# A change to a kernel

A Trainium2 kernel in Tile for eight cores. Each change is traced through the code before it is run; then its result is given, and at the end why.

## The inputs

From the reference program:

~~~python
kernel_name = 'mk_xattn_ffn_d1_seqx_r4_e00080'
~~~

The reference program's inputs, by name, type and shape, before any split over the cores:

~~~text
x: bfloat16 [16, 256, 512]
ctx_2048: bfloat16 [16, 256, 512]
L0_xattn_ssm_kernel: bfloat16 [32, 512]
L0_xattn_D: bfloat16 [32]
L0_ffn_gate_w: bfloat16 [512, 8]
L0_ffn_w_gate: bfloat16 [8, 512, 352]
L0_ffn_w_up: bfloat16 [8, 512, 352]
L0_ffn_w_down: bfloat16 [8, 352, 512]
L0_ffn_sw_gate: bfloat16 [512, 704]
L0_ffn_sw_up: bfloat16 [512, 704]
L0_ffn_sw_down: bfloat16 [704, 512]
~~~

## The kernel

This version passes the check below.

~~~python
import concourse.bass as bass
import concourse.tile as tile
from concourse import mybir
from concourse.libnrt import PhysicalAddress, get_dma_mask_from_physical, logical_to_physical_core_id
from concourse.masks import make_identity
BF = mybir.dt.bfloat16
F32 = mybir.dt.float32
I32 = mybir.dt.int32
U32 = mybir.dt.uint32
ACT = mybir.ActivationFunctionType
OP = mybir.AluOpType
AX = mybir.AxisListType
ET = mybir.EngineType
AXES = ("core_a", "core_b", "hbm")
EPS = 1e-5
def input_shard_spec():
    return {
        "x": (None, AXES, None),
        "ctx_2048": (None, AXES, None),
        "L0_xattn_ssm_kernel": (AXES, None),
        "L0_xattn_D": (AXES,),
    }
def with_ap(ap, dims, extra=0):
    return bass.AP(ap.tensor, ap.offset + extra, [list(ap.ap[0])] + [list(d) for d in dims])
def kernel(tc, ins, outs):
    nc = tc.nc
    x, ctx = ins["x"], ins["ctx_2048"]
    kern, Dv = ins["L0_xattn_ssm_kernel"], ins["L0_xattn_D"]
    gw = ins["L0_ffn_gate_w"]
    wg, wu, wd = ins["L0_ffn_w_gate"], ins["L0_ffn_w_up"], ins["L0_ffn_w_down"]
    sg, su, sd = ins["L0_ffn_sw_gate"], ins["L0_ffn_sw_up"], ins["L0_ffn_sw_down"]
    out = outs[0]
    import contextlib
    with contextlib.ExitStack() as es:
        P = es.enter_context(tc.sbuf_pool(name="persist", bufs=1))
        W = es.enter_context(tc.sbuf_pool(name="weights", bufs=1))
        dram = es.enter_context(tc.tile_pool(name="dram", bufs=1, space=bass.MemoryType.DRAM))
        C = 104
        xt = [P.tile([128, 512], BF, name=f"xt{h}") for h in range(4)]
        ct = [P.tile([128, 512], BF, name=f"ct{h}") for h in range(4)]
        kpad = dram.tile([4, 640], BF, name="kpad")
        zt = P.tile([4, 128], BF, name="zt")
        nc.vector.memset(zt[:], 0.0)
        zw = P.tile([128, 128], BF, name="zw")
        nc.vector.memset(zw[:], 0.0)
        H = P.tile([128, 4, 512], BF, name="H")
        dcol = P.tile([128, 4], BF, name="dcol")
        def load(eng, dst, src, h):
            eng.dma_start(out=dst[h][:], in_=src[:, h * 8:(h + 1) * 8, :].rearrange("b j l -> j b l"))
        nc.sync.dma_start(out=kpad[:, 128:640], in_=kern[:, :])
        nc.scalar.dma_start(out=kpad[:, 0:128], in_=zt[:])
        load(nc.sync, ct, ctx, 0)
        nc.sync.dma_start(out=dcol[:], in_=bass.AP(Dv[:].tensor, Dv[:].offset, [[0, 128], [1, 4]]))
        k0 = kpad[0:1, 128:640]
        load(nc.sync, xt, x, 0)
        load(nc.sync, ct, ctx, 1)
        mhalf = P.tile([128, 1], F32, name="mhalf")
        nc.vector.memset(mhalf[:], -0.5)
        warm = P.tile([128, 1], F32, name="warm")
        nc.scalar.activation(out=warm[:], in_=mhalf[:], func=ACT.Silu)
        nc.scalar.dma_start(out=H[:, 0, :], in_=bass.AP(k0.tensor, k0.offset - 127, [[1, 128], [1, 512]]))
        nc.scalar.dma_start(out=H[:, 1:4, :], in_=bass.AP(k0.tensor, k0.offset + 640 - 127, [[1, 128], [640, 3], [1, 512]]))
        load(nc.sync, xt, x, 1)
        for h in (2, 3):
            load(nc.sync, ct, ctx, h)
            load(nc.sync, xt, x, h)
        ident = P.tile([128, 128], BF, name="ident")
        make_identity(nc, ident[:])
        anti = P.tile([128, 128], BF, name="anti")
        nc.gpsimd.memset(anti[:], 0.0)
        nc.gpsimd.affine_select(out=anti[:], in_=anti[:], pattern=[[1, 128]], compare_op=OP.not_equal,
                                fill=1.0, base=-127, channel_multiplier=1)
        dcolf = P.tile([128, 4], F32, name="dcolf")
        nc.vector.tensor_copy(dcolf[:], dcol[:])
        dd = P.tile([128, 4, 128], BF, name="dd")
        def mkdd(h):
            (nc.gpsimd if h >= 2 else nc.vector).tensor_scalar(out=dd[:, h, :], in0=ident[:], scalar1=dcolf[:, h:h + 1], scalar2=None, op0=OP.mult)
        Yd = [dram.tile([512, 512], BF, name=f"Yd{g}") for g in range(2)]
        xnD = dram.tile([256, 512], BF, name="xnD")
        gws = W.tile([128, 4, 8], BF, name="gws")
        nc.sync.dma_start(out=gws[:], in_=gw[:, :].rearrange("(k p) e -> p k e", p=128))
        sgw = W.tile([128, 4, 704], BF, name="sgw")
        suw = W.tile([128, 4, 704], BF, name="suw")
        sdw = W.tile([128, 6, 512], BF, name="sdw")
        nc.sync.dma_start(out=sgw[:], in_=sg[:, :].rearrange("(k p) f -> p k f", p=128))
        nc.sync.dma_start(out=suw[:], in_=su[:, :].rearrange("(k p) f -> p k f", p=128))
        nc.sync.dma_start(out=sdw[:, 0:5, :], in_=sd[0:640, :].rearrange("(k p) f -> p k f", p=128))
        nc.sync.dma_start(out=sdw[0:64, 5, :], in_=sd[640:704, :])
        wgs, wus, wds, wdt = [], [], [], []
        WG = W.tile([128, 8, 4, 352], BF, name="WG")
        WU = W.tile([128, 8, 4, 352], BF, name="WU")
        WD = W.tile([128, 8, 3, 512], BF, name="WD")
        for e in range(8):
            nc.sync.dma_start(out=WG[:, e], in_=wg[e].rearrange("(k p) f -> p k f", p=128))
            nc.sync.dma_start(out=WU[:, e], in_=wu[e].rearrange("(k p) f -> p k f", p=128))
            nc.sync.dma_start(out=WD[:, e, 0:2, :], in_=wd[e][0:256, :].rearrange("(k p) f -> p k f", p=128))
            nc.sync.dma_start(out=WD[32:128, e, 2, :], in_=wd[e][256:352, :])
            wgs.append(WG[:, e]); wus.append(WU[:, e]); wds.append(WD[:, e])
        for g in range(2):
            nc.sync.dma_start(out=Yd[g][:, :].rearrange("(p a) f -> p (a f)", p=128), in_=with_ap(zw[:], [[0, 16], [1, 128]]))
        iotaf = P.tile([128, 256], F32, name="iotaf")
        nc.gpsimd.iota(iotaf[:], pattern=[[1, 256]], base=0, channel_multiplier=0, allow_small_or_imprecise_dtypes=True)
        iota0 = P.tile([128, 256], BF, name="iota0")
        iota1 = P.tile([128, C], BF, name="iota1")
        pcol = P.tile([128, 1], F32, name="pcol")
        nc.gpsimd.iota(pcol[:], pattern=[[0, 1]], base=0, channel_multiplier=1, allow_small_or_imprecise_dtypes=True)
        ones = P.tile([128, 128], BF, name="ones")
        nc.vector.memset(ones[:], 1.0)
        tri = P.tile([128, 128], BF, name="tri")
        nc.gpsimd.affine_select(out=tri[:], in_=ones[:], pattern=[[1, 128]], compare_op=OP.is_gt,
                                fill=0.0, base=0, channel_multiplier=-1)
        io8 = P.tile([128, 2, 8], F32, name="io8")
        nc.gpsimd.iota(io8[:], pattern=[[0, 2], [1, 8]], base=0, channel_multiplier=0, allow_small_or_imprecise_dtypes=True)
        ebase = P.tile([128, 2, 8], F32, name="ebase")
        nc.vector.memset(ebase[:], 2.718281828459045)
        Rm = []
        for g in range(2):
            r = P.tile([128, 2, 8, 6], BF, name=f"Rm{g}")
            nc.vector.memset(r[:, :, :, 3:4], 1.0)
            for h in range(2):
                nc.vector.memset(r[:, h, :, 1:2], 128.0 * h)
            Rm.append(r)
        stat = P.tile([128, 8, 6], F32, name="stat")
        mv = P.tile([128, 8, 2], F32, name="mv")
        ve = P.tile([128, 8, 1], F32, name="ve")
        rstd = P.tile([128, 8, 1], F32, name="rstd")
        nmr = P.tile([128, 8, 1], F32, name="nmr")
        def ln_a(i, src):
            nc.vector.bn_stats(out=stat[:, i, :], in_=src)
            nc.vector.bn_aggr(out=mv[:, i, :], in_=stat[:, i, :])
            nc.vector.tensor_scalar(out=ve[:, i, :], in0=mv[:, i, 1:2], scalar1=EPS, scalar2=None, op0=OP.add)
            nc.gpsimd.tensor_tensor(out=rstd[:, i, :], in0=ve[:, i, :], in1=mhalf[:], op=OP.pow)
        def ln_b(i, src, dst):
            nc.vector.tensor_scalar(out=dst, in0=src, scalar1=mv[:, i, 0:1], scalar2=rstd[:, i, :],
                                    op0=OP.subtract, op1=OP.mult)
        x2 = [P.tile([128, 512], F32, name=f"x2_{h}") for h in range(4)]
        xn = [P.tile([128, 512], BF, name=f"xn{h}") for h in range(4)]
        xnT = [P.tile([128, 4, 256], BF, name=f"xnT{g}") for g in range(2)]
        fin = [P.tile([128, 512], BF, name=f"fin{h}") for h in range(4)]
        comb = [P.tile([128, 2, 8], F32, name=f"comb{g}") for g in range(2)]
        combo = [P.tile([128, 2, 8], F32, name=f"combo{g}") for g in range(2)]
        posm = [P.tile([128, 2, 8], F32, name=f"posm{g}") for g in range(2)]
        flag = P.tile([128, 2], F32, name="flag")
        flagi = P.tile([128, 1], I32, name="flagi")
        ps = es.enter_context(tc.psum_pool(name="ps", bufs=6))
        pacc = es.enter_context(tc.psum_pool(name="pacc", bufs=2))
        F = es.enter_context(tc.sbuf_pool(name="ffn", bufs=2))
        aes = contextlib.ExitStack()
        A = aes.enter_context(tc.sbuf_pool(name="att", bufs=2))
        def hi6(m):
            return 64 if m == 5 else 128
        def bank(name="bank"):
            return ps.tile([128, 512], F32, name="bank", tag="bank")
        def bankT():
            return ps.tile([128, 1024], BF, name="bankT", tag="bank")
        G = [P.tile([128, 512], BF, name=f"G{h}") for h in range(4)]
        kTs, qTs, kvs, Ys = {}, {}, {}, {}
        def toep(h):
            gp = bank()
            nc.tensor.matmul(gp[:, 0:128], lhsT=ident[:], rhs=dd[:, h, :], start=True, stop=False)
            nc.tensor.matmul(gp[:, 0:128], lhsT=anti[:], rhs=H[:, h, 0:128], start=False, stop=True)
            nc.tensor.matmul(gp[:, 128:512], lhsT=anti[:], rhs=H[:, h, 128:512], start=True, stop=True)
            if h == 0:
                nc.scalar.copy(out=G[h][:, 0:128], in_=gp[:, 0:128])
                nc.scalar.copy(out=G[h][:, 128:512], in_=gp[:, 128:512])
            else:
                nc.scalar.copy(out=G[h][:], in_=gp[:])
        def wrapT(src, dst, dve=False):
            tp = bankT()[:, 0:512].rearrange("p (l a b) -> p l a b", l=4, a=8)
            for l in range(4):
                nc.tensor.transpose(tp[:, l].rearrange("p a b -> p (a b)"), src[:, l * 128:(l + 1) * 128], ident[:])
            if dve:
                nc.vector.tensor_copy(dst[:, :, 0:8, :], tp)
            else:
                nc.scalar.copy(out=dst[:, :, 0:8, :], in_=tp)
        def wr(dst):
            nc.vector.tensor_copy(dst[:, :, 8:12, :], dst[:, :, 0:4, :])
        qn = {}
        def tk(h):
            kTs[h] = A.tile([128, 4, 12, 16], BF, name="kT", bufs=3)
            wrapT(ct[h][:], kTs[h], dve=(h == 0))
        def qa(h):
            ln_a(h, xt[h][:])
        def qb(h):
            qn[h] = A.tile([128, 512], BF, name="q")
            ln_b(h, xt[h][:], qn[h][:])
        def tq(h):
            qTs[h] = A.tile([128, 4, 12, 16], BF, name="qT", bufs=3)
            wrapT(qn[h][:], qTs[h])
        def kvf(h, parts=1):
            kv = kvs[h] = A.tile([128, 4, 5, 128], BF, name="kv", bufs=3)
            kb = kTs[h][:]
            n = 4 // parts
            for i in range(parts):
                nc.vector.tensor_tensor(
                    out=kv[:, i * n:(i + 1) * n], in0=with_ap(kb, [[192, n], [0, 5], [1, 128]], extra=i * n * 192),
                    in1=with_ap(kb, [[192, n], [16, 5], [1, 128]], extra=i * n * 192), op=OP.mult)
        Bs = {}
        def conv(h, lts, later=None, last=3):
            kv = kvs[h]
            if lts[0] == 0:
                Ys[h] = A.tile([128, 4, 5, 128], BF, name="Y")
                Bs[h] = bank()
            Y = Ys[h]
            Bv = Bs[h][:].rearrange("p (l f) -> p l f", l=4)
            for lt in lts:
                Aps = bank()
                for mt in range(lt + 1):
                    d = lt - mt
                    lw = G[h][:, d * 128:(d + 1) * 128]
                    nc.tensor.matmul(Aps[:], lhsT=lw, rhs=kv[:, mt, 0:4, :], start=(mt == 0), stop=(mt == lt))
                    nc.tensor.matmul(Bv[:, lt, 0:64], lhsT=lw, rhs=kv[:, mt, 4, 0:64], start=(mt == 0), stop=(mt == lt))
                cp = [(Y[:, lt, 0:4, :].rearrange("p a b -> p (a b)"), Aps[:])]
                if lt == last:
                    cp.append((Y[:, :, 4, 0:64], Bv[:, :, 0:64]))
                for (dst, src) in cp:
                    if later is None:
                        nc.scalar.copy(out=dst, in_=src)
                    else:
                        later.append((dst, src))
        Zs, Os = {}, {}
        def zA(h):
            qT, Y = qTs[h], Ys[h]
            Zp = A.tile([128, 4, 5, 128], BF, name="Zp")
            nc.vector.tensor_tensor(out=Zp[:, :, 0:4, :], in0=with_ap(qT[:], [[192, 4], [16, 4], [1, 128]]), in1=Y[:, :, 0:4, :], op=OP.mult)
            nc.vector.tensor_tensor(out=Zp[:, :, 4, :].rearrange("p l (r f) -> p l r f", r=2),
                                    in0=with_ap(qT[:], [[192, 4], [64, 2], [1, 64]], extra=64),
                                    in1=with_ap(Y[:], [[640, 4], [0, 2], [1, 64]], extra=512), op=OP.mult)
            Zs[h] = [Zp, None]
        def zB(h):
            qT, Y = qTs[h], Ys[h]
            Zn = A.tile([128, 4, 3, 8, 16], BF, name="Zn")
            Yv = Y[:].rearrange("p l d (j b) -> p l d j b", b=16)
            for d in (1, 2, 3):
                nc.vector.tensor_tensor(out=Zn[:, :, d - 1, d:8, :], in0=qT[:, :, 0:8 - d, :], in1=Yv[:, :, d, 0:8 - d, :], op=OP.mult)
                nc.vector.tensor_tensor(out=Zn[:, :, d - 1, 0:d, :], in0=qT[:, :, 8 - d:8, :], in1=Yv[:, :, d, 8 - d:8, :], op=OP.mult)
            Zs[h][1] = Zn
        def o(h):
            Zp, Zn = Zs[h]
            O = Os[h] = pacc.tile([128, 512], F32, name="acc") if h < 3 else bank()
            for lt in range(4):
                if h < 2:
                    nc.tensor.matmul(O[:, lt * 128:(lt + 1) * 128], lhsT=ident[:], rhs=xt[h][:, lt * 128:(lt + 1) * 128], start=True, stop=False)
                for e in range(8):
                    lw = Zp[:, lt, e, :] if e < 5 else Zn[:, lt, e - 5].rearrange("p a b -> p (a b)")
                    nc.tensor.matmul(O[:, lt * 128:(lt + 1) * 128], lhsT=lw, rhs=ident[:], start=(e == 0 and h >= 2), stop=(e == 7))
        def fx(h):
            i = 4 + h
            if h >= 2:
                nc.vector.tensor_tensor(out=x2[h][:], in0=Os[h][:], in1=xt[h][:], op=OP.add)
            ln_a(i, (x2 if h >= 2 else Os)[h][:])
            nc.gpsimd.tensor_scalar(out=nmr[:, i, :], in0=rstd[:, i, :], scalar1=mv[:, i, 0:1], scalar2=-1.0, op0=OP.mult, op1=OP.mult)
        def xnf(h):
            i = 4 + h
            nc.scalar.activation(out=xn[h][:], in_=(x2 if h >= 2 else Os)[h][:], func=ACT.Identity, scale=rstd[:, i, :], bias=nmr[:, i, :])
        def xT(h):
            tp = bankT()[:, 0:512].rearrange("p (l a) -> p l a", l=4)
            for l in range(4):
                nc.tensor.transpose(tp[:, l], xn[h][:, l * 128:(l + 1) * 128], ident[:])
            nc.scalar.copy(out=xnT[h // 2][:, :, (h % 2) * 128:(h % 2 + 1) * 128], in_=tp)
        idw = {}
        ixs = {}
        idg = P.tile([128, 8, 1], I32, name="idg")
        p4096 = P.tile([128, 1], F32, name="p4096")
        Ss = {}
        R = [dict() for _ in range(2)]
        def logits(g):
            rp = R[g]["rp"] = bank()
            lg = rp[:, 0:16].rearrange("p (h e) -> p h e", h=2)
            for h in range(2):
                for k in range(4):
                    nc.tensor.matmul(lg[:, h, :], lhsT=xnT[g][:, k, h * 128:(h + 1) * 128], rhs=gws[:, k, :], start=(k == 0), stop=(k == 3))
        def rtop(g):
            lg = R[g]["rp"][:, 0:16].rearrange("p (h e) -> p h e", h=2)
            ls = F.tile([128, 2, 8], F32, name="ls")
            nc.vector.tensor_copy(ls[:], lg)
            mx = R[g]["mx"] = F.tile([128, 2, 8], F32, name="mx")
            mi = F.tile([128, 2, 8], U32, name="mi")
            for h in range(2):
                nc.vector.max(out=mx[:, h, :], in_=ls[:, h, :])
            ex = R[g]["ex"] = F.tile([128, 2, 8], F32, name="ex")
            nc.vector.tensor_tensor(out=ex[:], in0=mx[:], in1=mx[:, :, 0:1].to_broadcast([128, 2, 8]), op=OP.subtract)
            nc.gpsimd.tensor_tensor(out=ex[:], in0=ebase[:], in1=ex[:], op=OP.pow)
            for h in range(2):
                nc.vector.max_index(mi[:, h, :], mx[:, h, :], ls[:, h, :])
            mif = F.tile([128, 2, 2], F32, name="mif")
            nc.vector.tensor_copy(mif[:], mi[:, :, 0:2])
            ohs = R[g]["ohs"] = []
            for k in range(2):
                oh = F.tile([128, 2, 8], F32, name=f"oh{k}")
                nc.vector.tensor_tensor(out=oh[:], in0=io8[:], in1=mif[:, :, k:k + 1].to_broadcast([128, 2, 8]), op=OP.is_equal)
                ohs.append(oh)
            M = R[g]["M"] = F.tile([128, 2, 8], BF, name="M")
            nc.vector.tensor_tensor(out=M[:], in0=ohs[0][:], in1=ohs[1][:], op=OP.add)
        def ranks(g):
            rp, M = R[g]["rp"], R[g]["M"]
            rk = rp[:, 32:48].rearrange("p (h e) -> p h e", h=2)
            nc.tensor.matmul(rk[:, 0, :], lhsT=tri[:], rhs=M[:, 0, :], start=True, stop=True)
            nc.tensor.matmul(rk[:, 1, :], lhsT=ones[:], rhs=M[:, 0, :], start=True, stop=False)
            nc.tensor.matmul(rk[:, 1, :], lhsT=tri[:], rhs=M[:, 1, :], start=False, stop=True)
            nc.tensor.matmul(rp[:, 64:72], lhsT=ones[:], rhs=M[:, 0, :], start=True, stop=False)
            nc.tensor.matmul(rp[:, 64:72], lhsT=ones[:], rhs=M[:, 1, :], start=False, stop=True)
            nc.vector.scalar_tensor_tensor(out=posm[g][:], in0=rk, scalar=1.0, in1=M[:], op0=OP.add, op1=OP.mult)
            nc.vector.tensor_reduce(out=flag[:, g:g + 1], in_=rp[:, 64:72], op=OP.max, axis=AX.X)
            Ss[g] = F.tile([128, 2, 8, C], BF, name="S")
        def selS(g, e):
            eng = nc.gpsimd if (g == 0 and e >= 4) or (g == 1 and e == 0) else nc.vector
            for h in range(2):
                eng.tensor_scalar(out=Ss[g][:, h, e, :], in0=iota1[:], scalar1=posm[g][:, h, e:e + 1], scalar2=None, op0=OP.is_equal)
        def soft(g):
            ex, ohs = R[g]["ex"], R[g]["ohs"]
            sm = F.tile([128, 2, 1], F32, name="sm")
            nc.vector.tensor_reduce(out=sm[:], in_=ex[:], op=OP.add, axis=AX.X)
            nc.vector.reciprocal(sm[:], sm[:])
            wk = F.tile([128, 2, 2], F32, name="wk")
            nc.vector.tensor_tensor(out=wk[:], in0=ex[:, :, 0:2], in1=sm[:].to_broadcast([128, 2, 2]), op=OP.mult)
            t0 = F.tile([128, 2, 8], F32, name="t0")
            nc.vector.tensor_tensor(out=comb[g][:], in0=ohs[0][:], in1=wk[:, :, 0:1].to_broadcast([128, 2, 8]), op=OP.mult)
            nc.vector.tensor_tensor(out=t0[:], in0=ohs[1][:], in1=wk[:, :, 1:2].to_broadcast([128, 2, 8]), op=OP.mult)
            nc.vector.tensor_tensor(out=comb[g][:], in0=comb[g][:], in1=t0[:], op=OP.add)
            c4 = comb[g][:].rearrange("p h (e o) -> p h e o", o=1)
            nc.vector.tensor_copy(Rm[g][:, :, :, 2:3], ohs[1][:].rearrange("p h (e o) -> p h e o", o=1))
            nc.vector.tensor_copy(Rm[g][:, :, :, 4:5], c4)
            nc.vector.tensor_tensor(out=Rm[g][:, :, :, 5:6], in0=c4, in1=Rm[g][:, :, :, 4:5], op=OP.subtract)
            nc.vector.scalar_tensor_tensor(out=combo[g][:], in0=posm[g][:], scalar=float(C), in1=comb[g][:], op0=OP.is_gt, op1=OP.mult)
        def ids(g, es_=(0, 8)):
            lo, hi = es_
            ip = bank()
            for e in range(lo, hi):
                for h in range(2):
                    nc.tensor.matmul(ip[0:C, e * 6:e * 6 + 6], lhsT=Ss[g][:, h, e, :], rhs=Rm[g][:, h, e, :], start=(h == 0), stop=(h == 1))
            if lo == 0:
                idw[g] = F.tile([128, 8, 3], F32, name="idw")
                ixs[g] = F.tile([128, 8, 1], I32, name="ixs")
            iw = idw[g][0:C, lo:hi, :]
            nc.vector.tensor_reduce(out=iw, in_=ip[0:C, lo * 6:hi * 6].rearrange("p (e a b) -> p e a b", e=hi - lo, a=3), op=OP.add, axis=AX.X)
            t = F.tile([128, 8, 1], F32, name="ixt")[0:C, lo:hi, :]
            nc.vector.tensor_scalar(out=t, in0=iw[:, :, 1:2], scalar1=0.5, scalar2=p4096[0:C, :], op0=OP.is_lt, op1=OP.mult)
            nc.vector.scalar_tensor_tensor(out=t, in0=iw[:, :, 0:1], scalar=2.0, in1=t, op0=OP.mult, op1=OP.add)
            if g == 1:
                nc.vector.tensor_copy(idg[0:C], iw[:, :, 0:1])
            nc.vector.scalar_tensor_tensor(out=ixs[g][0:C, lo:hi, :], in0=iw[:, :, 1:2], scalar=-1.0, in1=t, op0=OP.add, op1=OP.add)
        acc = {}
        shT = {}
        sgs = {}
        sgu = W.tile([128, 4, 128], BF, name="sgu")
        def mksgu():
            nc.gpsimd.tensor_copy(sgu[:, :, 64:128], sgw[:, :, 640:704])
            nc.gpsimd.tensor_copy(sgu[:, :, 0:64], suw[:, :, 640:704])
        def sgp(g, m):
            if m == 0:
                shT[g] = F.tile([128, 6, 256], BF, name="shT", bufs=2)
            o = m * 128
            p = bank()
            if m == 5:
                for k in range(4):
                    nc.tensor.matmul(p[:, 0:256], lhsT=sgu[:, k, :], rhs=xnT[g][:, k, :], start=(k == 0), stop=(k == 3))
                sl = F.tile([128, 256], BF, name="sl", bufs=3)
                nc.scalar.activation(out=sl[0:64], in_=p[64:128, 0:256], func=ACT.Silu)
                sgs[g, m] = (p, sl)
                return
            for k in range(4):
                nc.tensor.matmul(p[:, 0:256], lhsT=sgw[:, k, o:o + 128], rhs=xnT[g][:, k, :], start=(k == 0), stop=(k == 3))
            for k in range(4):
                nc.tensor.matmul(p[:, 256:512], lhsT=suw[:, k, o:o + 128], rhs=xnT[g][:, k, :], start=(k == 0), stop=(k == 3))
            sl = F.tile([128, 256], BF, name="sl", bufs=3)
            nc.scalar.activation(out=sl[:], in_=p[:, 0:256], func=ACT.Silu)
            sgs[g, m] = (p, sl)
        def sgh(g, m, h):
            if h == 0:
                if m == 0:
                    shT[g] = F.tile([128, 6, 256], BF, name="shT", bufs=2)
                sgs[g, m] = (bank(), F.tile([128, 256], BF, name="sl", bufs=3))
            p, sl = sgs[g, m]
            o, c = m * 128, h * 128
            for (w, q) in ((sgw, 0), (suw, 256)):
                for k in range(4):
                    nc.tensor.matmul(p[:, q + c:q + c + 128], lhsT=w[:, k, o:o + 128], rhs=xnT[g][:, k, c:c + 128], start=(k == 0), stop=(k == 3))
            if h == 1:
                nc.scalar.activation(out=sl[:], in_=p[:, 0:256], func=ACT.Silu)
        def sgq(g, m, h):
            p, o, c = bank(), m * 128, h * 128
            for (w, q) in ((sgw, 0), (suw, 128)):
                for k in range(4):
                    nc.tensor.matmul(p[:, q:q + 128], lhsT=w[:, k, o:o + 128], rhs=xnT[g][:, k, c:c + 128], start=(k == 0), stop=(k == 3))
            sl = F.tile([128, 256], BF, name="sl", bufs=3)
            nc.scalar.activation(out=sl[:, 0:128], in_=p[:, 0:128], func=ACT.Silu)
            sgs[g, m, h] = (p, sl)
        def sgqm(g, m, h):
            p, sl = sgs[g, m, h]
            nc.vector.tensor_tensor(out=shT[g][:, m, h * 128:(h + 1) * 128], in0=p[:, 128:256], in1=sl[:, 0:128], op=OP.mult)
        def sgm(g, m):
            p, sl = sgs[g, m]
            if m == 5:
                nc.vector.tensor_tensor(out=shT[g][0:64, m, :], in0=p[0:64, 0:256], in1=sl[0:64], op=OP.mult)
                return
            nc.vector.tensor_tensor(out=shT[g][:, m, :], in0=p[:, 256:512], in1=sl[:], op=OP.mult)
        def sd_(g, ts, ms=(0, 1, 2, 3, 4, 5)):
            for t in ts:
                if ms[0] == 0:
                    acc[g, t] = pacc.tile([128, 512], F32, name="acc")
                a = acc[g, t]
                for m in ms:
                    nc.tensor.matmul(a[:], lhsT=shT[g][0:hi6(m), m, t * 128:(t + 1) * 128], rhs=sdw[0:hi6(m), m, :], start=(m == 0), stop=(g == 0 and m == 5))
        ND = (8, 3)
        xgT, hTs, ys, STs = {}, {}, {}, {}
        xss = {}
        def gather(e):
            xs = xss[e] = RP[0].tile([128, 512], BF, name="xs", bufs=5)
            nc.gpsimd.indirect_dma_start(out=xs[0:C, :], out_offset=None, in_=xnD[:, :],
                                         in_offset=bass.IndirectOffsetOnAxis(ap=idg[0:C, e, :], axis=0), bounds_check=255, oob_is_err=False)
        def disp(g, e):
            if g == 1:
                tp = bankT()[:, 0:4 * C].rearrange("p (k c) -> p k c", k=4)
                for k in range(4):
                    nc.tensor.transpose(tp[:, k, :], xss[e][0:C, k * 128:(k + 1) * 128], ident[0:C, 0:C])
                xg = xgT[g, e] = F.tile([128, 4, C], BF, name="xg", bufs=3)
                nc.vector.tensor_copy(xg[:], tp)
                return
            p = bank()
            pv = p[:, 0:4 * C].rearrange("p (k c) -> p k c", k=4)
            for k in range(4):
                for h in range(2):
                    nc.tensor.matmul(pv[:, k, :], lhsT=xn[2 * g + h][:, k * 128:(k + 1) * 128], rhs=Ss[g][:, h, e, :], start=(h == 0), stop=(h == 1))
            xg = xgT[g, e] = F.tile([128, 4, C], BF, name="xg", bufs=3)
            if g == 0 and e >= 2:
                nc.scalar.copy(out=xg[:], in_=pv)
            else:
                nc.vector.tensor_copy(xg[:], pv)
        def selT(g, e):
            if e < ND[g]:
                return
            ST = STs[g, e] = RP[0].tile([128, 256], BF, name=f"ST{g}", bufs=8 - ND[g])
            nc.vector.tensor_scalar(out=ST[0:C], in0=iota0[0:C], scalar1=idw[g][0:C, e, 0:1], scalar2=None, op0=OP.is_equal)
        def gateup(g, e):
            pg, pu = bank(), bank()
            for (p, w) in ((pg, wgs[e]), (pu, wus[e])):
                for m in range(3):
                    o = m * 128 if m < 2 else 224
                    for k in range(4):
                        nc.tensor.matmul(p[:, m * C:(m + 1) * C], lhsT=w[:, k, o:o + 128], rhs=xgT[g, e][:, k, :], start=(k == 0), stop=(k == 3))
            sl = F.tile([128, 3 * C], BF, name="slr")
            nc.scalar.activation(out=sl[:], in_=pg[:, 0:3 * C], func=ACT.Silu)
            hT = hTs[g, e] = F.tile([128, 3, C], BF, name="hTr", bufs=3)
            nc.vector.tensor_tensor(out=hT[:].rearrange("p m c -> p (m c)"), in0=pu[:, 0:3 * C], in1=sl[:], op=OP.mult)
        def down(g, e):
            p = bank()
            for m in range(3):
                nc.tensor.matmul(p[0:C, :], lhsT=hTs[g, e][:, m, :], rhs=wds[e][:, m, :], start=(m == 0), stop=(m == 2))
            y = ys[g, e] = (RP[0].tile([128, 512], BF, name="y1", bufs=8 - ND[g]) if e >= ND[g] else F.tile([128, 512], BF, name="y0", bufs=4))
            nc.scalar.activation(out=y[0:C], in_=p[0:C, :], func=ACT.Copy, scale=idw[g][0:C, e, 2:3])
            if e < ND[g]:
                nc.gpsimd.indirect_dma_start(out=Yd[g][:, :], out_offset=bass.IndirectOffsetOnAxis(ap=ixs[g][0:C, e, :], axis=0),
                                             in_=y[0:C, :], in_offset=None, bounds_check=511, oob_is_err=False)
        Yl = {}
        def yload(g, eng):
            for t in range(2):
                Yl[g, t] = RP[0].tile([128, 2, 512], BF, name="Yl", bufs=3)
                eng.dma_start(out=Yl[g, t][:], in_=Yd[g][t * 256:(t + 1) * 256, :].rearrange("(p k) f -> p k f", k=2))
        def yadd(g, ts=(0, 1)):
            for t in ts:
                h = 2 * g + t
                nc.vector.tensor_tensor(out=x2[h][:], in0=x2[h][:], in1=Yl[g, t][:, 0, :], op=OP.add)
                nc.vector.tensor_tensor(out=(fin if g == 0 else x2)[h][:], in0=x2[h][:], in1=Yl[g, t][:, 1, :], op=OP.add)
        def x2acc(t):
            nc.vector.tensor_tensor(out=x2[t][:], in0=acc[0, t][:], in1=x2[t][:], op=OP.add)
        def x2cp(t):
            nc.scalar.copy(out=x2[t][:], in_=Os[t][:])
        def combine(g, e, ts=(0, 1)):
            if e < ND[g]:
                return
            for t in ts:
                nc.tensor.matmul(acc[g, t][:], lhsT=STs[g, e][0:C, t * 128:(t + 1) * 128], rhs=ys[g, e][0:C, :], start=False, stop=(e == 7))
        def final(g, ts=(0, 1)):
            for t in ts:
                h = 2 * g + t
                nc.vector.tensor_tensor(out=fin[h][:], in0=acc[g, t][:], in1=x2[h][:], op=OP.add)
        def consts():
            nc.vector.tensor_copy(iota0[:], iotaf[:])
            nc.vector.tensor_scalar(out=p4096[:], in0=pcol[:], scalar1=4096.0, scalar2=None, op0=OP.add)
            nc.vector.tensor_scalar(out=iota1[:], in0=iotaf[:, 0:C], scalar1=1.0, scalar2=None, op0=OP.add)
            for g in range(2):
                nc.vector.tensor_copy(Rm[g][:, :, :, 0:1].rearrange("p a b c -> p (a b c)"), pcol[:].to_broadcast([128, 16]))
        RP = []
        def step(g, i, extra=None, extra2=None):
            if i + 2 < 8: disp(g, i + 2)
            if i + 1 < 8: gateup(g, i + 1)
            if i + 1 < 8: selT(g, i + 1)
            if extra: extra()
            if i < 8: down(g, i)
            if extra2: extra2()
            if i >= 1: combine(g, i - 1, (0,))
        mg = tc.manual_schedule(engines={ET.PE, ET.DVE, ET.Activation, ET.Pool})
        mg.__enter__()
        mkdd(0)
        junk = pacc.tile([128, 512], F32, name="acc")
        def heat(n):
            for _ in range(n):
                nc.tensor.matmul(junk[:], lhsT=zw[:], rhs=with_ap(zw[:], [[0, 4], [1, 128]]), start=True, stop=True)
        heat(7)
        tk(0); heat(3); wr(kTs[0]); kvf(0, 4); toep(0); mkdd(1); tk(1); heat(1); wr(kTs[1]); qa(0); kvf(1); mkdd(2); mkdd(3); qb(0); qa(1)
        for c in range(4):
            nc.gpsimd.memset(WD[0:32, 2 * c:2 * c + 2, 2, :], 0.0)
        conv(0, [0, 1]); toep(1); tk(2); wr(kTs[2]); conv(0, [2]); kvf(2); conv(0, [3]); qb(1)
        mksgu()
        conv(1, [0, 1]); tq(0); wr(qTs[0]); qa(2); zA(0); zB(0); toep(2); tk(3); conv(1, [2, 3]); tq(1); qb(2); wr(qTs[1]); toep(3)
        conv(2, [0, 1, 2, 3]); zA(1); zB(1); wr(kTs[3]); kvf(3); o(0); fx(0); tq(2); o(1); conv(3, [0, 1]); xnf(0); fx(1); wr(qTs[2])
        later = []
        conv(3, [3], later, 2); xT(0); conv(3, [2], later, 2); xnf(1); nc.scalar.copy(out=later[0][0], in_=later[0][1]); qa(3); zA(2); qb(3); sgh(0, 0, 0); sgh(0, 1, 0); xT(1); sgh(0, 2, 0)
        for (dst, src) in later[1:]:
            nc.scalar.copy(out=dst, in_=src)
        logits(0); zB(2); consts(); sgh(0, 0, 1); x2cp(0); x2cp(1); rtop(0); sgh(0, 1, 1); sgm(0, 0); tq(3); sgh(0, 2, 1); ranks(0); sgm(0, 1); wr(qTs[3]); o(2)
        zA(3); selS(0, 0); selS(0, 1); sgp(0, 3); sgm(0, 2); zB(3); sgp(0, 4); sgm(0, 3); fx(2); disp(0, 0); selS(0, 4); selS(0, 5); sgm(0, 4)
        sgp(0, 5); o(3); sgm(0, 5); soft(0); selS(0, 2); selS(0, 3); xnf(2)
        disp(0, 1); fx(3); selS(0, 6); selS(0, 7); sd_(0, [0]); gateup(0, 0); xT(2); ids(0, (0, 4)); selT(0, 0); xnf(3); sd_(0, [1]); x2acc(0); x2acc(1)
        def e0():
            logits(1); rtop(1); ids(0, (4, 8))
        def e1():
            ranks(1)
            nc.vector.tensor_tensor(out=flag[:, 0:1], in0=flag[:, 0:1], in1=flag[:, 1:2], op=OP.max)
            nc.vector.tensor_scalar(out=flagi[:], in0=flag[:, 0:1], scalar1=float(C) + 0.5, scalar2=None, op0=OP.is_gt)
            selS(1, 0)
        def ss(*a):
            for e in a:
                selS(1, e)
        def e2():
            soft(1)
            ss(1, 2)
        def e5():
            ids(1)
            gather(0)
            gather(1)
        extras = {0: lambda: xT(3), 1: e1, 2: e2, 3: lambda: ss(3, 4), 4: lambda: ss(5, 6, 7), 5: e5, 6: lambda: (gather(2), gather(3))}
        for i in range(7):
            step(0, i, extras.get(i), e0 if i == 0 else None)
            if i == 2:
                aes.close()
                RP.append(es.enter_context(tc.sbuf_pool(name="recvp", bufs=1)))
                recv = [RP[0].tile([128, 8, 512], BF, name=f"recv{h}") for h in range(4)]
            if i == 1:
                for t in range(2):
                    nc.sync.dma_start(out=xnD[t * 128:(t + 1) * 128, :], in_=xn[2 + t][:])
        rv = nc.values_load(flagi[0:1, 0:1], min_val=0, max_val=1)
        sgp(1, 0); down(0, 7); sgm(1, 0); yload(0, nc.sync); sgp(1, 1); sgm(1, 1); sgp(1, 2); sgm(1, 2)
        with tc.If(rv > 0):
            with tc.For_i(0, 8) as e:
                for g in range(2):
                    hT = F.tile([128, 3, 256], BF, name="ohT")
                    for m in range(3):
                        o = m * 128 if m < 2 else 224
                        p = bank()
                        for (w, q0) in ((WG, 0), (WU, 256)):
                            for k in range(4):
                                nc.tensor.matmul(p[:, q0:q0 + 256], lhsT=w[:, bass.ds(e, 1), k, o:o + 128].rearrange("p a f -> p (a f)"),
                                                 rhs=xnT[g][:, k, :], start=(k == 0), stop=(k == 3))
                        sl = F.tile([128, 256], BF, name="sl", bufs=3)
                        nc.scalar.activation(out=sl[:], in_=p[:, 0:256], func=ACT.Silu)
                        nc.vector.tensor_tensor(out=hT[:, m, :], in0=p[:, 256:512], in1=sl[:], op=OP.mult)
                    for t in range(2):
                        p = bank()
                        for m in range(3):
                            nc.tensor.matmul(p[:], lhsT=hT[:, m, t * 128:(t + 1) * 128],
                                             rhs=WD[:, bass.ds(e, 1), m, :].rearrange("p a f -> p (a f)"), start=(m == 0), stop=(m == 2))
                        x2t = x2[2 * g + t]
                        nc.vector.scalar_tensor_tensor(out=x2t[:], in0=p[:], scalar=combo[g][:, t, bass.ds(e, 1)], in1=x2t[:], op0=OP.mult, op1=OP.add)
        mg.__exit__(None, None, None)
        ov = out[:, :, :].rearrange("b (c h j) l -> c h j b l", c=8, h=4)
        def store(hs):
            last = hs[0] >= 2
            for h in hs:
                (nc.scalar if last else nc.sync).dma_start(out=ov[0, h], in_=fin[h][:])
            for h in hs:
                for c in range(1, 8):
                    (nc.gpsimd if last and c >= 5 else nc.sync).dma_start(out=ov[c, h], in_=recv[h][:, c, :])
        def exchange(cc, hs, send=True, wait=True):
            for arm in tc.SwitchCoreId(([ET.Pool, ET.SP] if hs[0] < 2 else [ET.Pool, ET.SP, ET.Activation]) if wait else [ET.Pool]):
                rank = arm.logical % 8
                if rank == 0:
                    if send:
                        cc.wait_entry_barrier(synchronizes=[])
                    if not wait:
                        continue
                    tot = sum(bin(get_dma_mask_from_physical(
                        logical_to_physical_core_id(arm.logical - rank + c, arm.node_id_4), arm.pa.phys)).count("1") for c in range(1, 8))
                    for h in hs:
                        cc.wait_inc(cc.sems[h], tot, acquire=[recv[h][:]])
                    store(hs)
                elif send:
                    dphys = logical_to_physical_core_id(arm.logical - rank, arm.node_id_4)
                    dpa = PhysicalAddress.from_phys(dphys)
                    mask = get_dma_mask_from_physical(arm.pa.phys, dphys)
                    for h in hs:
                        cc.remote_dma(recv[h][:, rank, :], fin[h][:], remote_sem=cc.sems[h],
                                      pid=dpa.pnc, routing_id=dpa.rid, dma_engine_mask=mask)
        eng = {ET.PE, ET.DVE, ET.Activation, ET.Pool}
        with tc.collective(replica_groups=[list(range(8))], shared_outs=[r[:] for r in recv], sems=4) as cc:
            with tc.manual_schedule(engines=eng):
                gather(4); gather(5)
                sgq(1, 3, 0); disp(1, 0); sgq(1, 4, 0); sgqm(1, 3, 0); disp(1, 1); gather(6); gather(7); sgp(1, 5); sgqm(1, 4, 0); gateup(1, 0); sgm(1, 5); sd_(1, [0])
                step(1, 0); step(1, 1, lambda: yadd(0, (0,))); step(1, 2, lambda: yadd(0, (1,)))
                yload(1, nc.gpsimd)
            exchange(cc, [0, 1], wait=False)
            with tc.manual_schedule(engines=eng):
                step(1, 3)
            exchange(cc, [0, 1], send=False)
            with tc.manual_schedule(engines=eng):
                for i in range(4, 7):
                    step(1, i)
                down(1, 7); combine(1, 6, (0,)); sgq(1, 3, 1); yadd(1, (0,)); combine(1, 7, (0,)); final(1, (0,)); sgq(1, 4, 1); sgqm(1, 3, 1)
                sd_(1, [1], (0, 1, 2, 5)); sgqm(1, 4, 1); yadd(1, (1,))
                for e in range(7):
                    combine(1, e, (1,))
                sd_(1, [1], (3, 4)); combine(1, 7, (1,))
                final(1, (1,))
            exchange(cc, [2, 3])
~~~

## The check

Each version is built for the chip and then run in the instruction-level simulator with its race detector on. The run must end, and the outputs must be finite and agree with the reference within bounds. A version can fail by a data race, a semaphore race, a deadlock, NaN or inf, wrong values, a read of memory that it has not written, or a refusal by the build. The simulator fills memory that was never written with NaN and refuses most reads of bytes that still belong to an earlier tile. Tile gives a tile its slot at its first write; tiles of one tag take their slots in the order in which the code first writes them, while other ready work may be reordered; a deadlock over slots is found when the kernel is built.

## Change 1, to the kernel above

~~~diff
--- before.py
+++ after.py
@@ -347,7 +347,12 @@
         def mksgu():
             nc.gpsimd.tensor_copy(sgu[:, :, 64:128], sgw[:, :, 640:704])
             nc.gpsimd.tensor_copy(sgu[:, :, 0:64], suw[:, :, 640:704])
-        def sgp(g, m):
+        def sga(g, m):
+            p = sgs[g, m]
+            sl = F.tile([128, 256], BF, name="sl", bufs=3)
+            nc.scalar.activation(out=sl[:], in_=p[:, 0:256], func=ACT.Silu)
+            sgs[g, m] = (p, sl)
+        def sgp(g, m, act=True):
             if m == 0:
                 shT[g] = F.tile([128, 6, 256], BF, name="shT", bufs=2)
             o = m * 128
@@ -363,9 +368,9 @@
                 nc.tensor.matmul(p[:, 0:256], lhsT=sgw[:, k, o:o + 128], rhs=xnT[g][:, k, :], start=(k == 0), stop=(k == 3))
             for k in range(4):
                 nc.tensor.matmul(p[:, 256:512], lhsT=suw[:, k, o:o + 128], rhs=xnT[g][:, k, :], start=(k == 0), stop=(k == 3))
-            sl = F.tile([128, 256], BF, name="sl", bufs=3)
-            nc.scalar.activation(out=sl[:], in_=p[:, 0:256], func=ACT.Silu)
-            sgs[g, m] = (p, sl)
+            sgs[g, m] = p
+            if act:
+                sga(g, m)
         def sgh(g, m, h):
             if h == 0:
                 if m == 0:
@@ -541,7 +546,7 @@
                 for t in range(2):
                     nc.sync.dma_start(out=xnD[t * 128:(t + 1) * 128, :], in_=xn[2 + t][:])
         rv = nc.values_load(flagi[0:1, 0:1], min_val=0, max_val=1)
-        sgp(1, 0); down(0, 7); sgm(1, 0); yload(0, nc.sync); sgp(1, 1); sgm(1, 1); sgp(1, 2); sgm(1, 2)
+        sgp(1, 0); down(0, 7); sgm(1, 0); yload(0, nc.sync); sgp(1, 1); sgm(1, 1); sgp(1, 2, False)
         with tc.If(rv > 0):
             with tc.For_i(0, 8) as e:
                 for g in range(2):
@@ -595,7 +600,7 @@
         eng = {ET.PE, ET.DVE, ET.Activation, ET.Pool}
         with tc.collective(replica_groups=[list(range(8))], shared_outs=[r[:] for r in recv], sems=4) as cc:
             with tc.manual_schedule(engines=eng):
-                gather(4); gather(5)
+                sga(1, 2); sgm(1, 2); gather(4); gather(5)
                 sgq(1, 3, 0); disp(1, 0); sgq(1, 4, 0); sgqm(1, 3, 0); disp(1, 1); gather(6); gather(7); sgp(1, 5); sgqm(1, 4, 0); gateup(1, 0); sgm(1, 5); sd_(1, [0])
                 step(1, 0); step(1, 1, lambda: yadd(0, (0,))); step(1, 2, lambda: yadd(0, (1,)))
                 yload(1, nc.gpsimd)
~~~

### Trace

1. Hunks in order.
   - Hunk 1 adds `sga(g, m)`: it takes `p = sgs[g, m]`, allocates an `sl` (pool `F`, 3 slots), runs Silu over `p[:, 0:256]` and stores `(p, sl)`.
   - Hunk 2 makes `sgp` store the bare `p`, then call `sga` if `act`. The m == 5 branch is untouched.
   - Hunk 3 turns `sgp(1, 2); sgm(1, 2)` before the `If` into `sgp(1, 2, False)`.
   - Hunk 4 puts `sga(1, 2); sgm(1, 2)` first in the collective's first manual schedule. One PSUM bank of tag `bank` (6 slots) now lives across the `If` and its loop.

2. Names. `sgs = {}` stands above `sga`. For the default calls, `sgp(0, 3)`, `sgp(0, 4)`, `sgp(1, 0)`, `sgp(1, 1)`, `sgp` stores `p` and `sga` at once replaces it by the tuple, so `sgm`'s `p, sl = sgs[g, m]` unpacks as before. The two m == 5 calls store their own tuple and return. For (1, 2) the bare `p` stays until `sga(1, 2)`, and `sgm(1, 2)` follows it directly. No other line reads `sgs[1, 2]`.

3. Operands. Silu reads fp32 from PSUM on ScalarE and writes bf16 to SBUF; the multiply on VectorE has one PSUM input, `p[:, 256:512]`, and one SBUF input. The Trainium skill's PSUM page allows both and limits VectorE to one PSUM tensor. Legal.

4. Contents of the held bank. Columns 0:256 are finished with k = 0..3, then 256:512 start with `start=True`. That clears the bits of the whole bank, but the data stays and the first group is complete. Nothing accumulates into it later, so waiting does not change its values.

5. Can the loop starve or overwrite the held bank? One trip makes, for each g, 3 gate/up banks and 2 down banks, so 10 per trip, 80 in eight trips. If slots were dealt in strict rotation, the sixth new bank after `p` would need `p`'s slot, whose readers come after the `If`: a deadlock. The question is whether slots rotate or come from whatever is free.

6. The passing code decides it. In `conv(1, [0, 1])` the first writes are Aps0, then Bs1, Aps1. Next come `tq(0)`, `toep(2)`, `tk(3)`, then `conv(1, [2, 3])` with Aps2 and Aps3. After Bs1 there are Aps1, tq, toep, tk, Aps2: five. Aps3 is the sixth, and strict rotation would give it Bs1's slot. Bs1 is read only at `if lt == last`, after Aps3's own matmuls, and those matmuls interleave with writes to Bs1. Strict rotation would therefore jam a kernel that builds. Slots come from the free ones.

7. Loop with five free banks. For g = 0, m = 0: one bank, 8 matmuls, Silu, multiply, release; m = 1 and m = 2 likewise; then t = 0, 1 take one bank each, released by the `scalar_tensor_tensor`. Every bank's readers come before any later bank needs them, so one slot would suffice. Trip e = 3 and trip e = 7 are the same. The held slot is not free, hence no loop tile writes it. If the `If` is not taken, nothing touches it.

8. Ordering across the control flow. The Silu must still wait for PE's last matmul into `p`. Tile emits that wait from the access history, and a PSUM tile already lives over a branch: `acc[1, 0]` is begun by `sd_(1, [0])` and used after `exchange(cc, [0, 1], wait=False)`. That exchange is a switch, not a `For_i`; how the loop's semaphore reset treats an outer PSUM tile is not printed, although `shT[1]`, written before and read after, crosses the same loop.

9. `sl` slots. Before the `If`, sl(1,0) and sl(1,1) are consumed. In the loop each `sl` is read by the next multiply. After it: sl(1,2) is written and read, then sgq(1,3,0), sgq(1,4,0), the sgqm of m = 3, sgp(1,5). At most three are live, and DVE's `sgm(1, 2)` is its first instruction there. No cycle.

10. Neighbours. Pool's `gather(5)` waits for no ScalarE or VectorE instruction that is behind `sgm(1, 2)` in a circle: `xs` has 5 slots, and gathers 0 to 4 fit. PE's next bank, in `sgq(1, 3, 0)`, finds free slots. `shT[1]` slice m = 2 is first read by `sd_(1, [0])`, later in the same schedule, and `sgm(1, 2)` precedes it in code.

11. Weighing. The riskiest new access is the late Silu read of `p` after a loop that draws on the same six banks. It is closed by the Bs1/Aps3 order of step 6, which shows free-slot allocation, and by each loop bank being read before the next is needed. The residual doubt is the loop boundary, where a build deadlock would be the form. Forecast: a pass.

Verdict before the run: it passes the check (chance of passing: 87 in 100).

### Result

The version deadlocked.

~~~text
concourse.bass_interp.DeadlockException: Deadlock detected!
Tile xs_1663 (needed by I-1666, InstDMACopy from kernel.py::415) is waiting for a slot of tag 'xs' (without tag= or offset=, a tile's tag is its name) of pool 'recvp' (bufs=5); all of that tag's slots are held by xs_1418, xs_1422, xs_1465, xs_1469, xs_1659.
Tile bank_1557 (needed by I-1543, BassTileConditionalBlock from kernel.py::550) is waiting for a slot of tag 'bank' (without tag= or offset=, a tile's tag is its name) of pool 'ps' (bufs=6); only 1 of that tag's slots is held (by bank_1534), but this control-flow block can't start until as many are free as its body uses.
If the tiles on a line above must be live at the same time, raise bufs= for their tag or give some of them another tag.
Core 0, ins I-1657, InstActivation from kernel.py::353 deadlocked waiting for instruction I-1638, InstActivation from kernel.py::562 to start in instruction I-1657
Core 0, ins I-1658, InstTensorTensor from kernel.py::402 deadlocked waiting for instruction I-1657, InstActivation from kernel.py::353 to complete in instruction I-1658
Core 0, ins I-1668, InstMatmult from kernel.py::390 deadlocked waiting for instruction I-1646, InstMatmult from kernel.py::567 to start in instruction I-1668
Core 0, ins I-1669, InstMatmult from kernel.py::390 deadlocked waiting for instruction I-1668, InstMatmult from kernel.py::390 to start in instruction I-1669
Core 0, ins I-1669, InstMatmult from kernel.py::390 deadlocked waiting for instruction I-1646, InstMatmult from kernel.py::567 to start in instruction I-1669
Core 0, ins I-1670, InstMatmult from kernel.py::390 deadlocked waiting for instruction I-1669, InstMatmult from kernel.py::390 to start in instruction I-1670
Core 0, ins I-1672, InstMatmult from kernel.py::390 deadlocked waiting for instruction I-1646, InstMatmult from
~~~

## Trying a fix

The `bank` line names the fault: conditional block I-1543 cannot start because bank_1534, one of six slots, is held. That tile is likely the `p = bank()` of `sgp(1, 2, False)`, whose readers hunk 4 moved behind the block. The body creates ten `bank` tiles, so its demand is likely all six slots. Serial reuse inside does not lower it, and step 7 wrongly needs one slot. The xs_1663 line follows: `gather(5)` needs a sixth `xs` slot, freed by `disp(1, 0)` behind the block. The Activation, VectorE and PE lines wait behind the block too; the message is cut. The held result needs a PSUM slot the body never draws on. `pacc` has two: `x2acc(0)` and `x2acc(1)` have read both accumulators, and `acc[1, 0]` begins later.

~~~diff
--- before.py
+++ after.py
@@ -357,5 +357,5 @@
                 shT[g] = F.tile([128, 6, 256], BF, name="shT", bufs=2)
             o = m * 128
-            p = bank()
+            p = bank() if act else pacc.tile([128, 512], F32, name="acc")
             if m == 5:
                 for k in range(4):
~~~

All six `bank` slots are free when the block starts, since earlier readers stand before it. The held tile takes one of two `acc` slots; `acc[1, 0]` can take the other, and `acc[1, 1]` comes after `sgm(1, 2)` has released the first. No PSUM is added. The loop draws on `sl` and `ohT`, neither held across it. The remaining risk is the PSUM dependency across the loop boundary, which `shT[1]` already crosses in SBUF, so a pass is likely. Chance of passing: 91 in 100.

The patched version passed the check.

The run confirms that holding the tile in `pacc` lets the block start, though it was not run on a chip. With the run of change 1 it shows that five were too few and six suffice. The patch cures the fault for the check and keeps the delayed Silu and multiply. What it gives up is one of the two `acc` slots until `sgm(1, 2)`; no other place needs mending.

## Why change 1 failed

The rule comes from the message: a control-flow block cannot start until as many slots of a tag are free as its body uses. The body of `with tc.If(rv > 0):` makes 10 `bank()` tiles against `bufs=6`, and five free slots were not enough. In the passing kernel `sgm(1, 2)` stood before the `If`, so no bank was held there and all six slots could be free.

On a chip. The build stops while the instructions are being ordered, so no program exists and nothing reaches a chip.

The trace in hindsight. Step 7 failed: "Every bank's readers come before any later bank needs them, so one slot would suffice." It let the block take slots one tile at a time. Counting the body's ten `bank()` calls as a demand of up to all six slots, against the five left free while `p` is read only after the `If`, would have shown the conflict.

Step 5's 80 is wrong as an allocation count: `tc.For_i` is a dynamic loop whose body is laid out once, so 10 tiles. Step 6's free-slot finding may stand, but step 5 had asked the wrong question: whether slots rotate or come from the free ones does not tell how many the block must have before it starts. The patched version passed with the held tile in another tag, so the held `bank` slot was what stopped the block.

Step 8's precedents bear on ordering but do not settle the slots: `acc[1, 0]` and `shT[1]` live across blocks that allocate nothing of their tags. Its doubt about semaphore resets aimed at the wrong thing. Step 10 said gathers 0 to 4 fit but left out that `gather(5)` must wait for `disp(1, 0)`. Step 11 named a build deadlock at the loop as residual doubt, yet ranked it away.

To carry over. When a tile stays held across a control-flow block such as a `tc.If`, compare the slots left free with what the block's whole body uses of that tag, since the block waits for them together before it starts. A body may make more tiles than the tag has slots: here ten tiles built with all six slots free and not with five.
